# batched two-layer hypergraph convolution block with layer normalisation and residual

A Trainium2 kernel in raw Bass, and a series of changes to it. Each change is traced through the code, then its result is given.

For each batch the kernel normalises `x`, turns `adj` into a 0/1 incidence, and runs six matmul stages A to F: nodes to edges and back, `w1t`, then `w2t`, edges and back, before adding the residual and `b2`. Operands are split into `HI` and `LO` parts so that low-precision matmuls keep accuracy. TensorE writes every stage into `acc_ring`, a ring of eight PSUM banks addressed by `place`, and the Scalar and Vector engines drain it. GpSimd adds residuals and prepares weight parts, and the sync queue issues loads, transposes and stores. Counting semaphores order the engines, and the first batches use unrolled opening code that also computes a beta-times-`w2t` row and the first degrees in two of the banks.

## The inputs

The reference program's inputs, by name, type and shape:

~~~text
x: float32 [8, 1024, 256]
adj: float32 [8, 1024, 1024]
L0_gnn_W1: float32 [512, 256]
L0_gnn_b1: float32 [512]
L0_gnn_gamma: float32 [512]
L0_gnn_beta: float32 [512]
L0_gnn_W2: float32 [256, 512]
L0_gnn_b2: float32 [256]
~~~

## The kernel

This version passes the check below. Parts that the changes do not touch are left out, as marked.

~~~python
from contextlib import ExitStack
import concourse.bass as bass
from concourse import mybir
ALU = mybir.AluOpType
ACT = mybir.ActivationFunctionType
RMAX = bass.bass_isa.ReduceOp.max
F32 = mybir.dt.float32
F16 = mybir.dt.float16
BF16 = mybir.dt.bfloat16
U32 = mybir.dt.uint32
P = 128
BANK = 512
HI, LO = 0, 1
H0_SCALE = 2.0 ** 8
PT_SCALE = 2.0 ** -7
W_SCALE = 2.0 ** 8
ZN_SCALE = 2.0 ** 4
XW_SCALE = 2.0 ** -7
BIAS_ROOM = 2.0 ** -8
TINY = 2.0 ** -100
LEAST = 2.0 ** -126
EXPONENT = 0x7F800000
EPS = 1e-5
class Batch:
    def __init__(self, loop, offset):
        self.loop, self.offset, self.slot = loop, offset, offset % 2
    def next(self, k):
        return Batch(self.loop, self.offset + k)
    def index(self):
        return self.loop + self.offset
    def count(self, per_batch, more):
        return self.loop * per_batch + (self.offset * per_batch + more)
def wait_reuse(eng, sem, value):
    if not (isinstance(value, int) and value <= 0):
        eng.wait_ge(sem, value)
def hypergraph_block(nc, x, adj, first_weights, w1t, b1, gamma, beta, w2t, b2, out):
    N, C, DIN = x.shape
    DH = w1t.shape[1]
    DOUT = w2t.shape[1]
    T = C // P
    DT = DIN // P
    HT_ = DH // P
    assert C == 1024 and T == 8 and DIN == DOUT == 256 and DH == BANK and N % 2 == 0 and N >= 4
    ONE = DIN
    LO_AT = DIN + 8
    HL = LO_AT + DIN
    GROUPS = 4
    GT = T // GROUPS
    QUARTERS = 4
    QT = T // QUARTERS
    X_STEPS, Z_STEPS, N_STEPS = 11, 11, 5
    EARLY_DEGREES = (3, 5)
    Z_BEHIND = 2
    ZRING = 6
    RING = 8
    BIAS_BANK, DEGREE_BANK = 7, 6
    WPARTS = 3
    CT_FIRST = 6
    PER_BATCH = 5 * T + 4
    with ExitStack() as ctx:
        def sb(name, shape, dt=F32):
            return ctx.enter_context(nc.sbuf_tensor(name, shape, dt))
        def sem(name):
            return ctx.enter_context(nc.semaphore(name))
        adj_in = sb("adj_in", [P, T, C])
        inc = sb("incidence", [P, 2, T, C], BF16)
        inc_t = sb("incidence_t", [P, 2, T, T, P], BF16)
        x_in = sb("x_in", [P, T, DIN])
# ... lines 69 to 106 left out
        acc_ring = ctx.enter_context(nc.psum_tensor("acc", [P, RING, BANK], F32))
        def place(stage, b, i):
            first = isinstance(b.loop, int) and b.offset == 0
            opening = isinstance(b.loop, int) and b.offset < 2
            last = isinstance(b.loop, int) and b.offset == N - 1
            k = b.offset
            if stage == "A":
                at = (0, 2 * T + 4)[k] if opening else 8 * T + PER_BATCH * (k - 2)
            elif stage == "B":
                at = T if first else 4 * T + 4 + PER_BATCH * (k - 1)
            elif stage == "C":
                at = T + 4 if first else 6 * T + PER_BATCH * (k - 1)
            elif stage == "D":
                at = 3 * T + 4 + PER_BATCH * k - (T if last else 0)
            elif stage == "E":
                at = 5 * T + PER_BATCH * k - (T + 4 if last else 0)
            else:
                at = 7 * T + PER_BATCH * k - (2 * T + 4 if last else 0)
            return (at + i) % RING
        def bank(stage, b, i):
            return acc_ring[:, place(stage, b, i), :]
        def u_tile(b, t):
            return res[:, b.slot, t, :] if b.offset < 2 else u[:, t // GT % 2, t % GT, :]
        def u_group(b, g):
            return res[:, b.slot, GT * g:GT * (g + 1), :] if b.offset < 2 else u[:, g % 2, :, :]
        def counts(b, half):
            at = place("A", b, T // 2 * half)
            return acc_ring[:, at:at + T // 2, ONE]
        x_loaded = sem("x_loaded")
        w_loaded = sem("w_loaded")
        adj_loaded = [sem(f"adj_loaded{q}") for q in range(QUARTERS)]
        x_first = sem("x_first")
        weights_loaded = sem("weights_loaded")
        w1_loaded = sem("w1_loaded")
        rows_loaded = sem("rows_loaded")
        stored = [sem(f"stored{q}") for q in range(QUARTERS)]
        ones_set = sem("ones_set")
        max_here = sem("max_here")
        max_all = sem("max_all")
        bias_step = sem("bias_step")
        w1_scale = sem("w1_scale")
        w2_scale = sem("w2_scale")
        x_half = sem("x_half")
        z_half = sem("z_half")
        col_loaded = sem("col_loaded")
        col_step = sem("col_step")
# ... lines 153 to 198 left out
        def rows(ap, b):
            if isinstance(b.loop, int):
                part = ap[b.offset:b.offset + 1]
            else:
                part = ap[bass.ds(b.index(), 1)]
            return part.rearrange("b (p t) d -> p (b t) d", t=T)
        block = ctx.enter_context(nc.Block())
        @block.sync
        def _(sp):
            def load_x(b):
                if 1 <= b.offset <= 2:
                    sp.wait_ge(x_added, b.count(T, 0))
                else:
                    wait_reuse(sp, res_ready, b.count(T, 0))
                sp.dma_start(x_in[:, :, :], rows(x, b)).then_inc(x_loaded, 16)
            def load_adj(b, q):
                wait_reuse(sp, inc_ready, b.count(T, QT * (q + 1) - T))
                sp.dma_start(adj_in[:, QT * q:QT * (q + 1), :],
                             rows(adj, b)[:, QT * q:QT * (q + 1), :]).then_inc(adj_loaded[q], 16)
            def load_edge_weights(b):
                if b.offset > 1:
                    sp.wait_ge(deg_done, b.count(T, 0))
                if isinstance(b.loop, int):
                    first = adj[b.offset:b.offset + 1, 0, :]
                else:
                    first = adj[bass.ds(b.index(), 1), 0, :]
                sp.dma_start(edge_w[:, :], first.to_broadcast([P, C])).then_inc(w_loaded, 16)
            def transpose_inc(b, q):
                ts = slice(QT * q, QT * (q + 1))
                sp.dma_start_transpose(inc_t[:, b.slot, ts, :, :].rearrange("p a k c -> p (a k) c"),
                                       inc[:, b.slot, ts, :].rearrange("p a e -> p (a e)"))\
                    .then_inc(inc_t_ready[q], 16)
            def transpose_z(b, q):
                slot = QT * q % ZRING
                sp.dma_start_transpose(zt[:, QT * q:QT * (q + 1), :, :].rearrange("p a k c -> p (a k) c"),
                                       zs[:, slot:slot + QT, :, :].rearrange("p a b h -> p (a b h)"))\
                    .then_inc(zt_ready[q], 16)
            def store(b, q):
                ts = slice(QT * q, QT * (q + 1))
                sp.dma_start(rows(out, b)[:, ts, :], res[:, b.slot, ts, :]).then_inc(stored[q], 16)
            def step(b, load=True, turn_h=True, turn_z=True):
                if turn_h:
                    load_edge_weights(b.next(2))
                for q in range(QUARTERS):
                    if turn_z:
                        sp.wait_ge(zs_ready, b.count(T, T + QT * (q + 1)))
                    if turn_h and q == QUARTERS - 1:
                        sp.wait_ge(inc_ready, b.count(QUARTERS, 3 * QUARTERS) * QT)
                    if turn_z and not turn_h:
                        transpose_z(b.next(1), q)
                        continue
                    sp.wait_ge(out_ready, b.count(QUARTERS, q + 1) * QT)
                    store(b, q)
                    if turn_z:
                        transpose_z(b.next(1), q)
                if turn_z and not turn_h:
                    for q in range(QUARTERS):
                        sp.wait_ge(out_ready, b.count(QUARTERS, q + 1) * QT)
                        store(b, q)
                if turn_h:
                    for q in range(QUARTERS):
                        transpose_inc(b.next(2), q)
                if load:
                    load_x(b.next(3))
                    for q in range(QUARTERS):
                        load_adj(b.next(3), q)
            b0, nxt = Batch(0, 0), Batch(0, 1)
            x_rows = rows(x, b0)
            sp.dma_start(x_in[:, 0:T // 2, :], x_rows[:, 0:T // 2, :]).then_inc(x_first, 16)
            sp.dma_start(x_in[:, T // 2:T, :], x_rows[:, T // 2:T, :]).then_inc(x_loaded, 16)
            for q in range(QUARTERS):
                load_adj(b0, q)
            sp.dma_start(gb[:, 1, :], beta).then_inc(weights_loaded, 16)
            sp.dma_start(gb[:, 0, :], gamma).then_inc(weights_loaded, 16)
            sp.dma_start(w_col[:, 0, :], first_weights).then_inc(col_loaded, 16)
            sp.dma_start(w1f, w1t.rearrange("(t p) h -> p t h", p=P)).then_inc(w1_loaded, 16)
            sp.dma_start(w2f, w2t.rearrange("(t p) o -> p t o", p=P)).then_inc(w2_loaded, 16)
            sp.dma_start(b2_row[:, :], b2.to_broadcast([P, DOUT])).then_inc(b2_loaded, 16)
            for q in range(2):
                sp.wait_ge(inc_ready, QT * (q + 1))
                transpose_inc(b0, q)
            load_x(nxt)
            for q in range(2, QUARTERS):
                sp.wait_ge(inc_ready, QT * (q + 1))
                transpose_inc(b0, q)
            for q in range(QUARTERS):
                load_adj(nxt, q)
            sp.dma_start(b1_row[:, :], b1.to_broadcast([P, DH])).then_inc(rows_loaded, 16)
            load_edge_weights(nxt)
            for q in range(QUARTERS - 1):
                sp.wait_ge(inc_ready, T + QT * (q + 1))
                transpose_inc(nxt, q)
            sp.wait_ge(inc_ready, 2 * T)
            transpose_inc(nxt, QUARTERS - 1)
            for q in range(QUARTERS):
                sp.wait_ge(zs_ready, QT * (q + 1))
                transpose_z(b0, q)
            load_x(Batch(0, 2))
# ... lines 297 to 303 left out
            for q in range(QUARTERS):
                sp.wait_ge(stored[q], 16 * N)
        @block.gpsimd
        def _(pool):
            nc.gpsimd.memset(h0[:, :, ONE:ONE + 1], 1.0).then_inc(ones_set, 1)
            def add_h0(b):
                for t in range(T):
                    pool.wait_ge(u_ready, b.count(T, t + 1))
                    nc.gpsimd.tensor_tensor(x_in[:, t, :], x_in[:, t, :], u_tile(b, t), ALU.add).then_inc(x_added, 1)
                pool.wait_ge(x_added, b.count(T, T))
            def add_b2(b):
                for t in range(T):
                    if t % QT == 0:
                        wait_reuse(pool, stored[t // QT], b.count(16, -16))
                    nc.gpsimd.tensor_tensor(res[:, b.slot, t, :], x_in[:, t, :], b2_row[:, :],
                                            ALU.add).then_inc(res_ready, 1)
            pool.wait_ge(weights_loaded, 32)
            for ht in range(HT_):
                last = nc.gpsimd.tensor_copy(beta_cols[:, ht, :], gb[:, 1, ht:ht + 1].to_broadcast([P, P]))
            last.then_inc(beta_ready, 1)
            pool.wait_ge(max_here, 1)
            nc.gpsimd.partition_all_reduce(wall[:, 0:2], wm[:, 0:2], P, RMAX).then_inc(max_all, 1)
            pool.wait_ge(w_hi, 1)
            pool.wait_ge(x_step, 2 * X_STEPS)
            nc.gpsimd.tensor_tensor(w1s[:, :, LO, :], w1f, w1s[:, :, HI, :], ALU.subtract).then_inc(w_ready, 1)
            pool.wait_ge(c_drained, T // 2)
            for t in range(T):
                nc.gpsimd.tensor_tensor(res[:, 1, t, :], x_in[:, t, :], res[:, 1, t, :], ALU.add).then_inc(x_added, 1)
            pool.wait_ge(w_hi, 2)
            nc.gpsimd.tensor_tensor(w2s[:, :, LO, :], gf, w2s[:, :, HI, :], ALU.subtract).then_inc(w_ready, 1)
            pool.wait_ge(x_added, 2 * T)
            add_h0(Batch(0, 2))
            pool.wait_ge(b2_loaded, 16)
            for slot in range(2):
                for t in range(T):
                    nc.gpsimd.tensor_tensor(res[:, slot, t, :], res[:, slot, t, :], b2_row[:, :],
                                            ALU.add).then_inc(res_ready, 1)
            add_b2(Batch(0, 2))
            for n in range(1, N - 2):
                add_h0(Batch(0, n + 2))
                add_b2(Batch(0, n + 2))
        @block.tensor
        def _(pe):
            def first_stage_a():
                b = Batch(0, 0)
                order = [(ct, et) for ct in range(CT_FIRST) for et in range(T)]
                order += [(ct, et) for et in range(T) for ct in range(CT_FIRST, T)]
                pe.wait_ge(ones_set, 1)
                for ct, et in order:
                    if et == 0:
                        pe.wait_ge(inc_ready, ct + 1)
                        pe.wait_ge(h0_ready, ct // GT + 1)
                    acc = bank("A", b, et)
                    cols = slice(P * et, P * (et + 1))
                    nc.tensor.matmul(acc[:, 0:ONE + 1], inc[:, b.slot, ct, cols], h0[:, ct, 0:ONE + 1],
                                     start=(ct == 0), stop=False)
                    last = nc.tensor.matmul(acc[:, 0:DIN], inc[:, b.slot, ct, cols], h0[:, ct, LO_AT:HL],
                                            start=False, stop=(ct == T - 1))
                    if ct == T - 1:
                        last.then_inc(a_done, 1)
            def bias_times_w2():
                pe.wait_ge(beta_ready, 1)
                pe.wait_ge(w2_loaded, 16)
                for ht in range(HT_):
                    last = nc.tensor.matmul(acc_ring[:, BIAS_BANK, 0:DOUT], beta_cols[:, ht, :], w2f[:, ht, :],
                                            start=(ht == 0), stop=(ht == HT_ - 1))
                last.then_inc(bias_done, 1)
            def first_degrees():
                pe.wait_ge(col_step, 5)
                for ct in range(T):
                    for et in range(T):
                        last = nc.tensor.matmul(acc_ring[:, DEGREE_BANK, WPARTS * ct:WPARTS * (ct + 1)],
                                                inc_t[:, 0, ct, et, :], w_part[:, et, :],
                                                start=(et == 0), stop=(et == T - 1))
                last.then_inc(first_degree, 1)
            def first_stage_b():
                b = Batch(0, 0)
                for half in range(2):
                    if half == 1:
                        bias_times_w2()
                    for q in (2 * half, 2 * half + 1):
                        pe.wait_ge(inc_t_ready[q], 16)
                    if half == 1:
                        first_degrees()
                    for et in range(T):
                        if half == 0:
                            pe.wait_ge(t1_ready, max(et + 1, 2))
                        for dt in range(DT):
                            acc = bank("B", b, 2 * half + dt)
                            for part in (HI, LO):
                                last = nc.tensor.matmul(acc[:, :], edge[:, et, part, P * dt:P * (dt + 1)],
                                                        inc_t[:, b.slot, 4 * half:4 * (half + 1), et, :],
                                                        start=(et == 0 and part == HI), stop=(et == T - 1 and part == LO))
                            if et == T - 1:
                                last.then_inc(b_done, 1)
            def stage_a(b):
                opening = isinstance(b.loop, int) and b.offset < 2
                pe.wait_ge(inc_ready, b.count(T, T))
                pe.wait_ge(h0_ready, b.count(GROUPS, GROUPS))
                for et in range(T):
                    if opening:
                        pe.wait_ge(c_drained, et + 1)
                    else:
                        pe.wait_ge(out_ready, b.next(-2).count(T, et + 1))
                    acc = bank("A", b, et)
                    cols = slice(P * et, P * (et + 1))
                    for ct in range(T):
                        nc.tensor.matmul(acc[:, 0:ONE + 1], inc[:, b.slot, ct, cols], h0[:, ct, 0:ONE + 1],
                                         start=(ct == 0), stop=False)
                        last = nc.tensor.matmul(acc[:, 0:DIN], inc[:, b.slot, ct, cols], h0[:, ct, LO_AT:HL],
                                                start=False, stop=(ct == T - 1))
                    last.then_inc(a_done, 1)
            def stage_b(b):
                for j in range(4):
# ... lines 418 to 424 left out
                    for et in range(T):
                        if j == 0:
                            pe.wait_ge(t1_ready, b.count(T, et + 1))
                        for part in (HI, LO):
                            last = nc.tensor.matmul(acc[:, :], edge[:, et, part, P * dt:P * (dt + 1)],
                                                    inc_t[:, b.slot, 4 * half:4 * (half + 1), et, :],
                                                    start=(et == 0 and part == HI), stop=(et == T - 1 and part == LO))
                    last.then_inc(b_done, 1)
            def stage_c(b):
                if isinstance(b.loop, int) and b.offset == 0:
                    pe.wait_ge(w_ready, 1)
                for t in range(T):
                    pe.wait_ge(pt_ready, b.count(4, 2 * (t // 4 + 1)))
                    if isinstance(b.loop, int) and b.offset == 0 and place("C", b, t) == DEGREE_BANK:
                        pe.wait_ge(deg_read, 1)
                    if isinstance(b.loop, int) and b.offset == 0 and place("C", b, t) == BIAS_BANK:
                        pe.wait_ge(bias_read, 1)
                    if not (isinstance(b.loop, int) and b.offset == 0):
                        pe.wait_ge(t2_ready, b.next(-1).count(T, t + 1))
                    acc = bank("C", b, t)
                    k = 0
                    for dt in range(DT):
                        for left, right in ((HI, HI), (HI, LO), (LO, HI)):
                            last = nc.tensor.matmul(acc[:, :], pt[:, dt, left, P * t:P * (t + 1)],
                                                    w1s[:, dt, right, :], start=(k == 0), stop=(k == 3 * DT - 1))
                            k += 1
                    last.then_inc(c_done, 1)
            def stage_d(b):
                final = isinstance(b.loop, int) and b.offset == N - 1
                if isinstance(b.loop, int) and b.offset == 0:
                    pe.wait_ge(w_ready, 2)
                for t in range(T):
                    if final:
# ... lines 458 to 464 left out
                    for ht in range(HT_):
                        for left, right in ((HI, HI), (HI, LO), (LO, HI)):
                            last = nc.tensor.matmul(acc[:, 0:DOUT], zt[:, t, HT_ * left + ht, :],
                                                    w2s[:, ht, right, :], start=(k == 0), stop=(k == 3 * HT_ - 1))
                            k += 1
                    last.then_inc(d_done, 1)
            def stage_e(b):
                final = isinstance(b.loop, int) and b.offset == N - 1
                for et in range(T):
# ... lines 474 to 480 left out
                    for ct in range(T):
                        if et == 0:
                            pe.wait_ge(xw_ready, b.count(T, ct + 1))
                        for part in (HI, LO):
                            last = nc.tensor.matmul(acc[:, 0:DOUT], inc[:, b.slot, ct, P * et:P * (et + 1)],
                                                    xw[:, ct, part, :],
                                                    start=(ct == 0 and part == HI), stop=(ct == T - 1 and part == LO))
                    last.then_inc(e_done, 1)
            def stage_f(b):
                final = isinstance(b.loop, int) and b.offset == N - 1
                for ct in range(T):
                    if final:
                        pe.wait_ge(t2_ready, b.count(T, ct + 1))
                    else:
                        pe.wait_ge(c_drained, b.next(1).count(T, ct + 1))
                    acc = bank("F", b, ct)
                    for et in range(T):
                        if ct == 0:
                            pe.wait_ge(t2_ready, b.count(T, et + 1))
                        for part in (HI, LO):
                            last = nc.tensor.matmul(acc[:, 0:DOUT], inc_t[:, b.slot, ct, et, :],
                                                    edge[:, et, part, :],
                                                    start=(et == 0 and part == HI), stop=(et == T - 1 and part == LO))
                    last.then_inc(f_done, 1)
            first_stage_a()
            first_stage_b()
            stage_c(Batch(0, 0))
            stage_a(Batch(0, 1))
            for n in range(N - 2):
                stage_d(Batch(0, n))
                stage_b(Batch(0, n + 1))
                stage_e(Batch(0, n))
                stage_c(Batch(0, n + 1))
                stage_f(Batch(0, n))
                stage_a(Batch(0, n + 2))
            stage_d(Batch(0, N - 2))
            stage_b(Batch(0, N - 1))
# ... lines 518 to 524 left out
        def _(act):
            def copy(o, i, **kw):
                return nc.scalar.activation(o, i, ACT.Copy, **kw)
            def root_x(b):
                act.wait_ge(x_step, b.count(X_STEPS, 4))
                nc.scalar.activation(x_ln[:, 1, :], x_ln[:, 0, :], ACT.Sqrt).then_inc(x_step, 1)
            def h0_tiles(b, g):
                if g == 0:
                    act.wait_ge(x_step, b.count(X_STEPS, X_STEPS))
                relu_tiles(b, g)
            def relu_tiles(b, g):
                if b.offset > 1:
                    act.wait_ge(x_added, b.count(T, GT * (g - 1)))
                    act.wait_ge(h0_ready, b.count(GROUPS, g - 1))
                for i in range(GT):
                    t = GT * g + i
                    nc.scalar.activation(u_tile(b, t), x_in[:, t, :], ACT.Relu, scale=x_ln[:, 4, t:t + 1],
                                         bias=x_ln[:, 6, t:t + 1]).then_inc(u_ready, 1)
            def h0_hi_part(b, g):
                act.wait_ge(u_ready, b.count(T, GT * (g + 1)))
                if g == 0:
                    wait_reuse(act, a_done, b.count(T, 0))
                copy(h0[:, GT * g:GT * (g + 1), 0:DIN], u_group(b, g), scale=H0_SCALE).then_inc(h0_hi, 1)
            def z_split(b, t):
                if t == 0 and b.offset == 0:
                    act.wait_ge(z_half, Z_STEPS)
                elif t == (T // 2 if b.offset == 0 else 0):
                    act.wait_ge(z_step, b.count(Z_STEPS, Z_STEPS))
                if t % QT == 0:
                    if t >= ZRING:
# ... lines 555 to 560 left out
            def drain_b(b, j):
                act.wait_ge(b_done, b.count(4, j + 1))
                if j == 0:
                    wait_reuse(act, c_done, b.count(T, 0))
                dt, half = j % 2, j // 2
                copy(pt[:, dt, HI, BANK * half:BANK * (half + 1)], bank("B", b, j), scale=PT_SCALE).then_inc(pt_hi, 1)
            def phase_b(b, bx):
                drain_b(b, 0)
# ... lines 569 to 583 left out
            def z_relu_tile(b, t):
                act.wait_ge(c_drained, b.count(T, t + 1))
                nc.scalar.activation(z[:, t, :], z[:, t, :], ACT.Relu).then_inc(z_relu, 1)
            def root_z(b):
                act.wait_ge(z_step, b.count(Z_STEPS, 4))
                nc.scalar.activation(z_ln[:, 1, :], z_ln[:, 0, :], ACT.Sqrt).then_inc(z_step, 1)
            def phase_c(b):
                for t in range(T):
                    z_relu_tile(b, t)
                root_z(b)
                for t in range(T):
                    z_split(b, t)
            def phase_d(b):
                for t in range(T):
                    act.wait_ge(xf_ready, b.count(T, t + 1))
                    copy(xw[:, t, HI, :], xf[:, t % 2, :]).then_inc(xw_hi, 1)
            def phase_e(b):
                if isinstance(b.loop, int) and b.offset == N - 1:
                    act.wait_ge(f_done, b.count(T, 0))
                else:
                    act.wait_ge(b_done, b.count(4, 8))
                for et in range(T):
                    act.wait_ge(e_done, b.count(T, et + 1))
                    copy(edge[:, et, HI, :], bank("E", b, et)[:, 0:DOUT], scale=be[:, b.slot, et:et + 1]).then_inc(t2_hi, 1)
            def t1_hi_part(b, et):
                act.wait_ge(be_step, b.count(4, 2 * (et // (T // 2)) + 2))
                copy(edge[:, et, HI, :], bank("A", b, et)[:, 0:DIN], scale=be[:, b.slot, et:et + 1]).then_inc(t1_hi, 1)
            def phase_a(b):
                act.wait_ge(f_done, b.count(T, -T))
                for et in range(T):
                    t1_hi_part(b, et)
# ... lines 615 to 617 left out
            act.wait_ge(x_half, 4)
            nc.scalar.activation(x_ln[:, 1, 0:T // 2], x_ln[:, 0, 0:T // 2], ACT.Sqrt).then_inc(x_half, 1)
            act.wait_ge(x_half, X_STEPS)
            for g in range(GROUPS // 2):
                relu_tiles(b0, g)
                h0_hi_part(b0, g)
            act.wait_ge(x_step, 4)
            nc.scalar.activation(x_ln[:, 1, T // 2:T], x_ln[:, 0, T // 2:T], ACT.Sqrt).then_inc(x_step, 1)
            act.wait_ge(x_step, X_STEPS)
            for g in range(GROUPS // 2, GROUPS):
                relu_tiles(b0, g)
                h0_hi_part(b0, g)
            act.wait_ge(weights_loaded, 32)
            act.wait_ge(w2_loaded, 16)
            for ht in range(HT_):
                last = copy(gf[:, ht, :], w2f[:, ht, :], scale=gb[:, 0, ht:ht + 1])
            last.then_inc(gamma_w2, 1)
            for et in range(T):
                t1_hi_part(b0, et)
            act.wait_ge(w1_scale, 5)
            copy(w1s[:, :, HI, :], w1f, scale=wr[:, 2:3])
            copy(w1f, w1f, scale=wr[:, 2:3]).then_inc(w_hi, 1)
            root_x(b1_)
            drain_b(b0, 0)
            drain_b(b0, 1)
# ... lines 643 to 650 left out
            z_relu_tile(b0, 1)
            copy(gf, gf, scale=wr[:, 3:4]).then_inc(w_hi, 1)
            for t in range(2, T // 2 + 1):
                z_relu_tile(b0, t)
            act.wait_ge(z_half, 4)
            nc.scalar.activation(z_ln[:, 1, 0:T // 2], z_ln[:, 0, 0:T // 2], ACT.Sqrt).then_inc(z_half, 1)
            for t in range(T // 2 + 1, T):
                z_relu_tile(b0, t)
# ... lines 659 to 687 left out
        def _(dve):
            V = nc.vector
# ... lines 690 to 703 left out
            def inverse_root(ln, step_sem, b, steps, scale, ts=slice(0, T)):
                s, root, y, tmp, rstd = (ln[:, i, ts] for i in range(5))
                dve.wait_ge(step_sem, b.count(steps, 5))
                V.reciprocal(y, root).then_inc(step_sem, 1)
                dve.wait_ge(step_sem, b.count(steps, 6))
                V.tensor_tensor(tmp, y, y, ALU.mult).then_inc(step_sem, 1)
                dve.wait_ge(step_sem, b.count(steps, 7))
                V.tensor_tensor(tmp, tmp, s, ALU.mult).then_inc(step_sem, 1)
                dve.wait_ge(step_sem, b.count(steps, 8))
                V.tensor_scalar(tmp, tmp, -0.5 * scale, 1.5 * scale, ALU.mult, ALU.add).then_inc(step_sem, 1)
                dve.wait_ge(step_sem, b.count(steps, 9))
                V.tensor_tensor(rstd, tmp, y, ALU.mult).then_inc(step_sem, 1)
                dve.wait_ge(step_sem, b.count(steps, 10))
                V.scalar_tensor_tensor(out=ln[:, 6, ts], in0=ln[:, 5, ts], scalar=-1.0, in1=rstd, op0=ALU.mult,
                                       op1=ALU.mult).then_inc(step_sem, 1)
            def x_stats(b):
                dve.wait_ge(x_loaded, b.count(16, 16))
                for t in range(T):
                    V.bn_stats(stat[:, t, :], x_in[:, t, :]).then_inc(x_stat, 1)
                variance(x_ln, x_stat, x_step, b, X_STEPS, DIN)
            def h0_lo(b, g):
                dve.wait_ge(h0_hi, b.count(GROUPS, g + 1))
                ts = slice(GT * g, GT * (g + 1))
                V.scalar_tensor_tensor(out=h0[:, ts, LO_AT:HL], in0=u_group(b, g), scalar=H0_SCALE,
                                       in1=h0[:, ts, 0:DIN], op0=ALU.mult, op1=ALU.subtract).then_inc(h0_ready, 1)
            def incidence(b, q):
                dve.wait_ge(adj_loaded[q], b.count(16, 16))
                if q == 0:
                    wait_reuse(dve, e_done, b.count(T, -T))
                for ct in range(QT * q, QT * (q + 1)):
                    V.tensor_scalar(inc[:, b.slot, ct, :], adj_in[:, ct, :], 0.0, None,
                                    ALU.not_equal).then_inc(inc_ready, 1)
            def degree(b, ct):
                if ct == 0:
                    dve.wait_ge(w_loaded, b.count(16, 0))
                    dve.wait_ge(inc_ready, b.count(T, T))
                wait_reuse(dve, deg_done, b.count(T, ct))
                V.scalar_tensor_tensor(out=junk[:, :], in0=inc[:, b.slot, ct, :], scalar=1.0, in1=edge_w[:, :],
                                       op0=ALU.mult, op1=ALU.mult,
                                       accum_out=deg[:, ct:ct + 1]).then_inc(deg_done, 1)
# ... lines 744 to 757 left out
            def second_degree_factor(b):
                V.tensor_scalar(dn2[:, b.slot, :], dn_tmp[:, 2, :], wr[:, 5:6], None, ALU.mult).then_inc(dn_step, 1)
            def b_lo(b, j):
                dve.wait_ge(pt_hi, b.count(4, j + 1))
                dt, half = j % 2, j // 2
                cols = slice(BANK * half, BANK * (half + 1))
                V.scalar_tensor_tensor(out=pt[:, dt, LO, cols], in0=bank("B", b, j), scalar=PT_SCALE,
                                       in1=pt[:, dt, HI, cols], op0=ALU.mult, op1=ALU.subtract).then_inc(pt_ready, 1)
# ... lines 766 to 786 left out
            def drain_c(b, t):
                dve.wait_ge(c_done, b.count(T, t + 1))
                V.scalar_tensor_tensor(out=z[:, t, :], in0=bank("C", b, t)[:, :], scalar=dn1[:, b.slot, t:t + 1],
                                       in1=b1_row[:, :], op0=ALU.mult, op1=ALU.add).then_inc(c_drained, 1)
            def z_stats(b, t):
                dve.wait_ge(z_relu, b.count(T, t + 1))
                V.bn_stats(stat[:, t, :], z[:, t, :]).then_inc(z_stat, 1)
            def phase_c(b):
                for t in range(T + 1):
                    if t < T:
                        if t == 0:
                            dve.wait_ge(dn_step, b.count(N_STEPS, N_STEPS))
                            wait_reuse(dve, d_done, b.count(T, 0))
                        drain_c(b, t)
                    if t >= 1:
                        z_stats(b, t - 1)
                variance(z_ln, z_stat, z_step, b, Z_STEPS, DH)
            def z_lo(b, t):
                dve.wait_ge(zs_hi, b.count(T, t + 1))
                V.tensor_tensor(zs[:, t % ZRING, LO, :], z[:, t, :], zs[:, t % ZRING, HI, :],
                                ALU.subtract).then_inc(zs_ready, 1)
            def phase_d(b, bd=None):
                def add_bias(t):
                    dve.wait_ge(d_done, b.count(T, t + 1))
                    if t >= 2:
                        dve.wait_ge(xw_ready, b.count(T, t - 1))
                    V.scalar_tensor_tensor(out=xf[:, t % 2, :], in0=bank("D", b, t)[:, 0:DOUT], scalar=XW_SCALE,
                                           in1=bw_row[:, :], op0=ALU.mult, op1=ALU.add).then_inc(xf_ready, 1)
                def xw_lo(t):
                    dve.wait_ge(xw_hi, b.count(T, t + 1))
                    V.tensor_tensor(xw[:, t, LO, :], xf[:, t % 2, :], xw[:, t, HI, :],
                                    ALU.subtract).then_inc(xw_ready, 1)
                for t in range(T):
                    add_bias(t)
# ... lines 821 to 825 left out
            def phase_e(b, bd):
                for et in range(T):
                    dve.wait_ge(t2_hi, b.count(T, et + 1))
                    V.scalar_tensor_tensor(out=edge[:, et, LO, :], in0=bank("E", b, et)[:, 0:DOUT],
                                           scalar=be[:, b.slot, et:et + 1], in1=edge[:, et, HI, :],
                                           op0=ALU.mult, op1=ALU.subtract).then_inc(t2_ready, 1)
                    ct = et + len(EARLY_DEGREES)
                    if bd is not None and ct < T:
                        degree(bd, ct)
                    if bd is not None and ct == T:
                        node_inverse(bd)
            def phase_f(b, bi, bz):
                if bz is not None:
                    inverse_root(z_ln, z_step, bz, Z_STEPS, ZN_SCALE)
                for ct in range(T):
# ... lines 841 to 849 left out
                    if bz is not None and ct >= Z_BEHIND:
                        z_lo(bz, ct - Z_BEHIND)
            def edge_inverse(b, half):
                hs = slice(T // 2 * half, T // 2 * (half + 1))
                dve.wait_ge(a_done, b.count(T, T // 2 * (half + 1)))
                V.tensor_scalar(be_cnt[:, hs], counts(b, half), 1.0, None, ALU.max).then_inc(be_step, 1)
                dve.wait_ge(be_step, b.count(4, 2 * half + 1))
                V.reciprocal(be[:, b.slot, hs], be_cnt[:, hs]).then_inc(be_step, 1)
            def t1_lo_part(b, et):
                dve.wait_ge(t1_hi, b.count(T, et + 1))
                V.scalar_tensor_tensor(out=edge[:, et, LO, :], in0=bank("A", b, et)[:, 0:DIN],
                                       scalar=be[:, b.slot, et:et + 1], in1=edge[:, et, HI, :],
                                       op0=ALU.mult, op1=ALU.subtract).then_inc(t1_ready, 1)
            def phase_a(b, bz):
                for et in range(T):
                    if et % (T // 2) == 0:
                        edge_inverse(b, et // (T // 2))
                    if et < Z_BEHIND:
                        z_lo(bz, T - Z_BEHIND + et)
                    t1_lo_part(b, et)
            def split_weights():
                dve.wait_ge(col_loaded, 16)
                V.tensor_copy(w_part[:, :, 0], w_col[:, 0, :]).then_inc(col_step, 1)
                for k in range(1, WPARTS):
                    dve.wait_ge(col_step, 2 * k - 1)
                    V.tensor_tensor(w_col[:, k, :], w_col[:, k - 1, :], w_part[:, :, k - 1],
                                    ALU.subtract).then_inc(col_step, 1)
                    dve.wait_ge(col_step, 2 * k)
                    V.tensor_copy(w_part[:, :, k], w_col[:, k, :]).then_inc(col_step, 1)
            def largest(i, src):
                return V.tensor_reduce(wm[:, i:i + 1], src, mybir.AxisListType.XY, ALU.max,
                                       apply_absolute_value=True)
            def factor(i, step_sem, power):
                dve.wait_ge(max_all, 1)
                V.tensor_scalar(wall[:, i:i + 1], wall[:, i:i + 1], TINY, None, ALU.max).then_inc(step_sem, 1)
                dve.wait_ge(step_sem, 1)
                V.tensor_scalar(wp[:, i:i + 1].bitcast(U32), wall[:, i:i + 1].bitcast(U32), EXPONENT, None,
                                ALU.bitwise_and).then_inc(step_sem, 1)
                dve.wait_ge(step_sem, 2)
                V.reciprocal(wr[:, i:i + 1], wp[:, i:i + 1]).then_inc(step_sem, 1)
                V.tensor_scalar(wr[:, 4 + i:5 + i], wp[:, i:i + 1], power, None, ALU.mult).then_inc(step_sem, 1)
                dve.wait_ge(step_sem, 4)
                V.tensor_scalar(wr[:, 2 + i:3 + i], wr[:, i:i + 1], W_SCALE, None, ALU.mult).then_inc(step_sem, 1)
# ... lines 893 to 904 left out
            h0_lo(b0, 0)
            variance(x_ln, x_stat, x_step, b0, X_STEPS, DIN, upper)
            h0_lo(b0, 1)
            inverse_root(x_ln, x_step, b0, X_STEPS, 1.0, upper)
            incidence(b0, 1)
            h0_lo(b0, 2)
            incidence(b0, 2)
            h0_lo(b0, 3)
            incidence(b0, 3)
            for g in range(GROUPS):
                ts = slice(GT * g, GT * (g + 1))
                V.tensor_tensor(res[:, 0, ts, :], x_in[:, ts, :], res[:, 0, ts, :], ALU.add).then_inc(x_added, GT)
            split_weights()
            dve.wait_ge(w1_loaded, 16)
            largest(0, w1f)
            dve.wait_ge(gamma_w2, 1)
            largest(1, gf).then_inc(max_here, 1)
            for half in range(2):
                edge_inverse(b0, half)
                for et in range(T // 2 * half, T // 2 * (half + 1)):
                    t1_lo_part(b0, et)
            factor(0, w1_scale, 1.0 / (H0_SCALE * PT_SCALE * W_SCALE))
            x_stats(nxt)
            inverse_root(x_ln, x_step, nxt, X_STEPS, 1.0)
            b_lo(b0, 0)
            b_lo(b0, 1)
            dve.wait_ge(bias_done, 1)
            largest(2, acc_ring[:, BIAS_BANK:BIAS_BANK + 1, 0:DOUT]).then_inc(bias_step, 1)
            V.tensor_copy(bw_row[:, :], acc_ring[:, BIAS_BANK, 0:DOUT]).then_inc(bias_read, 1)
            dve.wait_ge(bias_step, 1)
            V.scalar_tensor_tensor(out=wall[:, 1:2], in0=wm[:, 2:3], scalar=BIAS_ROOM, in1=wall[:, 1:2],
                                   op0=ALU.mult, op1=ALU.max).then_inc(bias_step, 1)
            dve.wait_ge(bias_step, 2)
            factor(1, w2_scale, 1.0 / (ZN_SCALE * W_SCALE * XW_SCALE))
            incidence(nxt, 0)
            h0_lo(nxt, 0)
            dve.wait_ge(first_degree, 1)
            V.tensor_reduce(deg[:, :], acc_ring[:, DEGREE_BANK, 0:WPARTS * T].rearrange("p (t k) -> p t k", k=WPARTS),
                            mybir.AxisListType.X, ALU.add).then_inc(deg_done, T)
            dve.wait_ge(deg_done, T)
            dve.sem_inc(deg_read, 1)
# ... lines 946 to 983 left out
            dve.wait_ge(w2_scale, 5)
            dve.wait_ge(bias_read, 1)
            V.tensor_scalar(bw_row[:, :], bw_row[:, :], wr[:, 1:2], ZN_SCALE * W_SCALE * XW_SCALE,
                            ALU.mult, ALU.mult).then_inc(bias_step, 1)
            second_degree_factor(b0)
            z_lo(b0, 4)
# ... lines 990 to 1015 left out
def kernel(x, adj, L0_gnn_W1, L0_gnn_b1, L0_gnn_gamma, L0_gnn_beta, L0_gnn_W2, L0_gnn_b2):
# ... lines 1017 to 1031 left out
    ins = [nc.dram_tensor(name, a.shape, mybir.dt.from_np(a.dtype), kind="ExternalInput").ap()
           for name, a in arrays.items()]
    out = nc.dram_tensor("out", arrays["x"].shape, F32, kind="ExternalOutput").ap()
# ... lines 1035 to 1037 left out
~~~

## The check

Each version is built for the chip and then run in the instruction-level simulator with its race detector on. The run must end, and the outputs must be finite and agree with the reference within bounds. A version can fail by a data race (a PSUM bank conflict among them), a semaphore race, a deadlock, NaN or inf, wrong values, a read of memory that it has not written, or a refusal by the build. The simulator fills memory that was never written with NaN and refuses most reads of bytes that still belong to an earlier tile.

## Change 1, to the kernel above

~~~diff
--- before.py
+++ after.py
@@ -502,6 +502,7 @@
                                                     edge[:, et, part, :],
                                                     start=(et == 0 and part == HI), stop=(et == T - 1 and part == LO))
                     last.then_inc(f_done, 1)
+            bias_times_w2()
             first_stage_a()
             first_stage_b()
             stage_c(Batch(0, 0))
@@ -627,7 +628,7 @@
             for g in range(GROUPS // 2, GROUPS):
                 relu_tiles(b0, g)
                 h0_hi_part(b0, g)
-            act.wait_ge(weights_loaded, 32)
+            act.wait_ge(weights_loaded, 16)
             act.wait_ge(w2_loaded, 16)
             for ht in range(HT_):
                 last = copy(gf[:, ht, :], w2f[:, ht, :], scale=gb[:, 0, ht:ht + 1])
~~~

The change adds a `bias_times_w2()` call ahead of `first_stage_a()`, keeps the call in `first_stage_b`, and lowers the Scalar engine's wait on `weights_loaded` from 32 to 16. Two things are to be checked: whether `gb[:, 0, :]` has fully landed when that wait passes, and whether `bias_done` at 1 means that `BIAS_BANK` holds the finished bias sums while the Vector engine reads it.

`sp.dma_start(gb[:, 1, :], beta)` and `sp.dma_start(gb[:, 0, :], gamma)` each end in `.then_inc(weights_loaded, 16)` with no wait between them, so the semaphore runs to 32 and gamma is issued second. The Trainium skill (DMA: Bandwidth & Descriptors) states that the 16 counts come from engines that finish independently, and that two transfers in flight on one semaphore can mix counts. A wait for 16 passes on beta's counts alone, on a mixture, or after both. Gamma need not have landed when this wait passes. The version breaks at this wait.

`bias_done` now counts to 2. The early call fills bank 7, `first_stage_a` overwrites it at et = 7, and the second call writes it again. `dve.wait_ge(bias_done, 1)` passes on the early call, and `b_lo(b0, 1)` ahead of it covers TensorE only through half 0, so the read races the second call. That fault comes later: the Vector engine first passes `dve.wait_ge(gamma_w2, 1)`, posted behind the Scalar copy.

Verdict: it fails with a semaphore race.

Result: the version failed with a semaphore race.

~~~text
SemaphoreRace: Activation (I-6071) waits for semaphore $107 weights_loaded >= 16, which can be met by SP (I-58) (incremented it to 16) and also by SP (I-59) (incremented it to 32): on hardware the wait may pass after either.
~~~

## Change 2, to the kernel above

~~~diff
--- before.py
+++ after.py
@@ -53,7 +53,8 @@
     Z_BEHIND = 2
     ZRING = 6
     RING = 8
-    BIAS_BANK, DEGREE_BANK = 7, 6
+    DEGREE_BANK = 6
+    BIAS_AT = LO_AT
     WPARTS = 3
     CT_FIRST = 6
     PER_BATCH = 5 * T + 4
@@ -129,6 +130,7 @@
             return res[:, b.slot, t, :] if b.offset < 2 else u[:, t // GT % 2, t % GT, :]
         def u_group(b, g):
             return res[:, b.slot, GT * g:GT * (g + 1), :] if b.offset < 2 else u[:, g % 2, :, :]
+        bias_sums = acc_ring[:, 6:8, BIAS_AT:BIAS_AT + P]
         def counts(b, half):
             at = place("A", b, T // 2 * half)
             return acc_ring[:, at:at + T // 2, ONE]
@@ -137,6 +139,7 @@
         adj_loaded = [sem(f"adj_loaded{q}") for q in range(QUARTERS)]
         x_first = sem("x_first")
         weights_loaded = sem("weights_loaded")
+        beta_loaded = sem("beta_loaded")
         w1_loaded = sem("w1_loaded")
         rows_loaded = sem("rows_loaded")
         stored = [sem(f"stored{q}") for q in range(QUARTERS)]
@@ -266,13 +269,13 @@
             x_rows = rows(x, b0)
             sp.dma_start(x_in[:, 0:T // 2, :], x_rows[:, 0:T // 2, :]).then_inc(x_first, 16)
             sp.dma_start(x_in[:, T // 2:T, :], x_rows[:, T // 2:T, :]).then_inc(x_loaded, 16)
+            sp.dma_start(w2f, w2t.rearrange("(t p) o -> p t o", p=P)).then_inc(w2_loaded, 16)
+            sp.dma_start(gb[:, 1, :], beta).then_inc(beta_loaded, 16)
             for q in range(QUARTERS):
                 load_adj(b0, q)
-            sp.dma_start(gb[:, 1, :], beta).then_inc(weights_loaded, 16)
             sp.dma_start(gb[:, 0, :], gamma).then_inc(weights_loaded, 16)
             sp.dma_start(w_col[:, 0, :], first_weights).then_inc(col_loaded, 16)
             sp.dma_start(w1f, w1t.rearrange("(t p) h -> p t h", p=P)).then_inc(w1_loaded, 16)
-            sp.dma_start(w2f, w2t.rearrange("(t p) o -> p t o", p=P)).then_inc(w2_loaded, 16)
             sp.dma_start(b2_row[:, :], b2.to_broadcast([P, DOUT])).then_inc(b2_loaded, 16)
             for q in range(2):
                 sp.wait_ge(inc_ready, QT * (q + 1))
@@ -317,7 +320,7 @@
                         wait_reuse(pool, stored[t // QT], b.count(16, -16))
                     nc.gpsimd.tensor_tensor(res[:, b.slot, t, :], x_in[:, t, :], b2_row[:, :],
                                             ALU.add).then_inc(res_ready, 1)
-            pool.wait_ge(weights_loaded, 32)
+            pool.wait_ge(beta_loaded, 16)
             for ht in range(HT_):
                 last = nc.gpsimd.tensor_copy(beta_cols[:, ht, :], gb[:, 1, ht:ht + 1].to_broadcast([P, P]))
             last.then_inc(beta_ready, 1)
@@ -364,9 +367,10 @@
             def bias_times_w2():
                 pe.wait_ge(beta_ready, 1)
                 pe.wait_ge(w2_loaded, 16)
-                for ht in range(HT_):
-                    last = nc.tensor.matmul(acc_ring[:, BIAS_BANK, 0:DOUT], beta_cols[:, ht, :], w2f[:, ht, :],
-                                            start=(ht == 0), stop=(ht == HT_ - 1))
+                for half in range(2):
+                    for ht in range(HT_):
+                        last = nc.tensor.matmul(bias_sums[:, half, :], beta_cols[:, ht, :],
+                                                w2f[:, ht, P * half:P * (half + 1)], start=(ht == 0), stop=(ht == HT_ - 1))
                 last.then_inc(bias_done, 1)
             def first_degrees():
                 pe.wait_ge(col_step, 5)
@@ -379,8 +383,6 @@
             def first_stage_b():
                 b = Batch(0, 0)
                 for half in range(2):
-                    if half == 1:
-                        bias_times_w2()
                     for q in (2 * half, 2 * half + 1):
                         pe.wait_ge(inc_t_ready[q], 16)
                     if half == 1:
@@ -437,7 +439,6 @@
                     pe.wait_ge(pt_ready, b.count(4, 2 * (t // 4 + 1)))
                     if isinstance(b.loop, int) and b.offset == 0 and place("C", b, t) == DEGREE_BANK:
                         pe.wait_ge(deg_read, 1)
-                    if isinstance(b.loop, int) and b.offset == 0 and place("C", b, t) == BIAS_BANK:
                         pe.wait_ge(bias_read, 1)
                     if not (isinstance(b.loop, int) and b.offset == 0):
                         pe.wait_ge(t2_ready, b.next(-1).count(T, t + 1))
@@ -502,6 +503,7 @@
                                                     edge[:, et, part, :],
                                                     start=(et == 0 and part == HI), stop=(et == T - 1 and part == LO))
                     last.then_inc(f_done, 1)
+            bias_times_w2()
             first_stage_a()
             first_stage_b()
             stage_c(Batch(0, 0))
@@ -627,7 +629,7 @@
             for g in range(GROUPS // 2, GROUPS):
                 relu_tiles(b0, g)
                 h0_hi_part(b0, g)
-            act.wait_ge(weights_loaded, 32)
+            act.wait_ge(weights_loaded, 16)
             act.wait_ge(w2_loaded, 16)
             for ht in range(HT_):
                 last = copy(gf[:, ht, :], w2f[:, ht, :], scale=gb[:, 0, ht:ht + 1])
@@ -914,7 +916,6 @@
             for g in range(GROUPS):
                 ts = slice(GT * g, GT * (g + 1))
                 V.tensor_tensor(res[:, 0, ts, :], x_in[:, ts, :], res[:, 0, ts, :], ALU.add).then_inc(x_added, GT)
-            split_weights()
             dve.wait_ge(w1_loaded, 16)
             largest(0, w1f)
             dve.wait_ge(gamma_w2, 1)
@@ -924,13 +925,14 @@
                 for et in range(T // 2 * half, T // 2 * (half + 1)):
                     t1_lo_part(b0, et)
             factor(0, w1_scale, 1.0 / (H0_SCALE * PT_SCALE * W_SCALE))
+            split_weights()
             x_stats(nxt)
             inverse_root(x_ln, x_step, nxt, X_STEPS, 1.0)
             b_lo(b0, 0)
             b_lo(b0, 1)
             dve.wait_ge(bias_done, 1)
-            largest(2, acc_ring[:, BIAS_BANK:BIAS_BANK + 1, 0:DOUT]).then_inc(bias_step, 1)
-            V.tensor_copy(bw_row[:, :], acc_ring[:, BIAS_BANK, 0:DOUT]).then_inc(bias_read, 1)
+            largest(2, bias_sums).then_inc(bias_step, 1)
+            V.tensor_copy(bw_row[:, :].rearrange("p (a o) -> p a o", o=P), bias_sums).then_inc(bias_read, 1)
             dve.wait_ge(bias_step, 1)
             V.scalar_tensor_tensor(out=wall[:, 1:2], in0=wm[:, 2:3], scalar=BIAS_ROOM, in1=wall[:, 1:2],
                                    op0=ALU.mult, op1=ALU.max).then_inc(bias_step, 1)
~~~

The change computes the bias product before `first_stage_a()` into `bias_sums`, spare columns of banks 6 and 7, with earlier loads, a separate `beta_loaded` and a later `split_weights()`. Two things are to be checked: whether `bias_sums` keeps its values through `first_stage_a` until `bias_read`, and whether the `first_degrees` writes to `DEGREE_BANK` are kept apart from the Vector engine's reads of `bias_sums`.

`bias_sums` is `acc_ring[:, 6:8, BIAS_AT:BIAS_AT + P]` with `BIAS_AT` = 256 + 8, so it occupies columns 264 to 391 of banks 6 and 7. `first_stage_a` writes columns 0 to 256, and its `start=(ct == 0)` clears written-bits, not data. `first_stage_b` uses banks 0 to 3, `first_degrees` columns 0 to 23 of bank 6, and `stage_c` enters bank 6 at t = 2 behind `pe.wait_ge(bias_read, 1)`. The bytes survive.

The Vector read follows `dve.wait_ge(bias_done, 1)`, posted before `first_stage_a`. Its last link to TensorE is `b_lo(b0, 1)`, which through `pt_hi` covers `b_done` at 2, the end of half 0. `first_degrees` comes in half 1 and waits for `inc_t_ready` and `col_step` at 5, all five counts posted before the read. The Vector engine awaits `first_degree` after the read, and TensorE first awaits `bias_read` in `stage_c`. So `largest(2, bias_sums)` and the degree matmuls can be in bank 6 together. The Trainium skill (PSUM — Partial Sum Buffer) makes that a collision on the chip even at disjoint columns.

Verdict: it fails with a data race.

Result: the version failed with a data race.

~~~text
PsumBankConflict: PSUM bank conflict (core 0): DVE READ(acc) and the earlier PE WRITE(acc) both use PSUM bank 6, partitions 0-31, and nothing orders them: the earlier instruction is PE instruction #232 and engine DVE is only synchronized with PE instructions through #168. Two engines may not access one 2048-byte PSUM bank within the same 32-partition quadrant at the same time, reads included and whether or not their bytes overlap (here partitions 0-127 on PE and 0-127 on DVE): the bank is one single-ported RAM per partition and the hardware does not arbitrate. On trn2 the NEFF runs to completion and NRT reports TRAINIUM_NC_ERROR_TYPE_PSUM_COLLISION (NRT_EXEC_COMPLETED_WITH_ERR, code 1004), a colliding read can return corrupted data and a colliding Activation or DVE write is mostly dropped; measured for every pairing of a PE write, an Activation read or write and a DVE read or write in one block, clean across quadrants and across banks. Order the two with a semaphore wait, or put them on different banks. (neuron-cc's scheduler fences such pairs, in a pass concourse does not run; Tile serializes the accesses to each PSUM bank.)
[cut]
~~~

## Change 3, to the kernel above

~~~diff
--- before.py
+++ after.py
@@ -326,11 +326,12 @@
             pool.wait_ge(w_hi, 1)
             pool.wait_ge(x_step, 2 * X_STEPS)
             nc.gpsimd.tensor_tensor(w1s[:, :, LO, :], w1f, w1s[:, :, HI, :], ALU.subtract).then_inc(w_ready, 1)
-            pool.wait_ge(c_drained, T // 2)
+            pool.wait_ge(inc_ready, 2 * T)
+            pool.wait_ge(w_hi, 2)
+            nc.gpsimd.tensor_tensor(w2s[:, :, LO, :], gf, w2s[:, :, HI, :], ALU.subtract).then_inc(w_ready, 1)
+            pool.wait_ge(z_half, Z_STEPS)
             for t in range(T):
                 nc.gpsimd.tensor_tensor(res[:, 1, t, :], x_in[:, t, :], res[:, 1, t, :], ALU.add).then_inc(x_added, 1)
-            pool.wait_ge(w_hi, 2)
-            nc.gpsimd.tensor_tensor(w2s[:, :, LO, :], gf, w2s[:, :, HI, :], ALU.subtract).then_inc(w_ready, 1)
             pool.wait_ge(x_added, 2 * T)
             add_h0(Batch(0, 2))
             pool.wait_ge(b2_loaded, 16)
~~~

The change moves GpSimd's `w2s` low-part subtraction ahead of its `res[:, 1]` additions, and replaces the `c_drained` wait with waits on `inc_ready` and `z_half`. Two things are to be checked: whether `z_half` can reach `Z_STEPS` without any engine first needing the delayed `x_added` increments, and whether every earlier access to `res[:, 1]` is ordered before the in-place additions.

The Scalar engine posts one `z_half` count with its `Sqrt`, after `act.wait_ge(z_half, 4)`; `inverse_root` adds six more behind the fifth, making 11. Ahead of that `Sqrt` stand `z_relu_tile(b0, t)` through t = 4, which need `c_drained` at 5. Batch 0's `stage_c` behind them waits for `w_ready` at 1, `pt_ready`, `deg_read` and `bias_read`, not `x_added`. `load_x(nxt)` needs `x_added` at 8, which the Vector engine posts as four times `GT` = 2. `load_x(Batch(0, 2))` needs 16 but stands behind every `load_adj(nxt, q)` and `transpose_inc(nxt, q)`, and behind `transpose_z(b0, q)`, whose `zs_ready` needs `z_split` to pass its own wait for `z_half` at 11. `relu_tiles` waits only when `b.offset > 1`. `w_hi` at 2 follows `z_relu_tile(b0, 1)`. TensorE's `stage_a(Batch(0, 1))` awaits `inc_ready` at 16 anyway, ahead of `stage_d`, which awaits `w_ready` at 2. No circle forms.

`res[:, 1]` is written by batch 1's `relu_tiles` and read through `u_group` by `h0_hi_part` and `h0_lo`. The deleted line ordered the additions behind `c_drained` at `T // 2` = 4. The new wait includes a count issued after `c_drained` reached 5, so it contains that ordering. `pool.wait_ge(x_added, 2 * T)` still precedes `add_h0(Batch(0, 2))`.

Verdict: it passes the check.

Result: the version passed the check.

## Change 4, to the kernel above

~~~diff
--- before.py
+++ after.py
@@ -53,7 +53,8 @@
     Z_BEHIND = 2
     ZRING = 6
     RING = 8
-    BIAS_BANK, DEGREE_BANK = 7, 6
+    BIAS_BANK, DEGREE_BANK = 6, 5
+    BIAS_AT = LO_AT
     WPARTS = 3
     CT_FIRST = 6
     PER_BATCH = 5 * T + 4
@@ -129,6 +130,7 @@
             return res[:, b.slot, t, :] if b.offset < 2 else u[:, t // GT % 2, t % GT, :]
         def u_group(b, g):
             return res[:, b.slot, GT * g:GT * (g + 1), :] if b.offset < 2 else u[:, g % 2, :, :]
+        bias_sums = acc_ring[:, BIAS_BANK:BIAS_BANK + 2, BIAS_AT:BIAS_AT + P]
         def counts(b, half):
             at = place("A", b, T // 2 * half)
             return acc_ring[:, at:at + T // 2, ONE]
@@ -137,6 +139,7 @@
         adj_loaded = [sem(f"adj_loaded{q}") for q in range(QUARTERS)]
         x_first = sem("x_first")
         weights_loaded = sem("weights_loaded")
+        beta_loaded = sem("beta_loaded")
         w1_loaded = sem("w1_loaded")
         rows_loaded = sem("rows_loaded")
         stored = [sem(f"stored{q}") for q in range(QUARTERS)]
@@ -266,13 +269,13 @@
             x_rows = rows(x, b0)
             sp.dma_start(x_in[:, 0:T // 2, :], x_rows[:, 0:T // 2, :]).then_inc(x_first, 16)
             sp.dma_start(x_in[:, T // 2:T, :], x_rows[:, T // 2:T, :]).then_inc(x_loaded, 16)
+            sp.dma_start(w2f, w2t.rearrange("(t p) o -> p t o", p=P)).then_inc(w2_loaded, 16)
+            sp.dma_start(gb[:, 1, :], beta).then_inc(beta_loaded, 16)
             for q in range(QUARTERS):
                 load_adj(b0, q)
-            sp.dma_start(gb[:, 1, :], beta).then_inc(weights_loaded, 16)
             sp.dma_start(gb[:, 0, :], gamma).then_inc(weights_loaded, 16)
             sp.dma_start(w_col[:, 0, :], first_weights).then_inc(col_loaded, 16)
             sp.dma_start(w1f, w1t.rearrange("(t p) h -> p t h", p=P)).then_inc(w1_loaded, 16)
-            sp.dma_start(w2f, w2t.rearrange("(t p) o -> p t o", p=P)).then_inc(w2_loaded, 16)
             sp.dma_start(b2_row[:, :], b2.to_broadcast([P, DOUT])).then_inc(b2_loaded, 16)
             for q in range(2):
                 sp.wait_ge(inc_ready, QT * (q + 1))
@@ -317,7 +320,7 @@
                         wait_reuse(pool, stored[t // QT], b.count(16, -16))
                     nc.gpsimd.tensor_tensor(res[:, b.slot, t, :], x_in[:, t, :], b2_row[:, :],
                                             ALU.add).then_inc(res_ready, 1)
-            pool.wait_ge(weights_loaded, 32)
+            pool.wait_ge(beta_loaded, 16)
             for ht in range(HT_):
                 last = nc.gpsimd.tensor_copy(beta_cols[:, ht, :], gb[:, 1, ht:ht + 1].to_broadcast([P, P]))
             last.then_inc(beta_ready, 1)
@@ -502,6 +505,7 @@
                                                     edge[:, et, part, :],
                                                     start=(et == 0 and part == HI), stop=(et == T - 1 and part == LO))
                     last.then_inc(f_done, 1)
+            bias_times_w2()
             first_stage_a()
             first_stage_b()
             stage_c(Batch(0, 0))
@@ -627,7 +631,7 @@
             for g in range(GROUPS // 2, GROUPS):
                 relu_tiles(b0, g)
                 h0_hi_part(b0, g)
-            act.wait_ge(weights_loaded, 32)
+            act.wait_ge(weights_loaded, 16)
             act.wait_ge(w2_loaded, 16)
             for ht in range(HT_):
                 last = copy(gf[:, ht, :], w2f[:, ht, :], scale=gb[:, 0, ht:ht + 1])
@@ -914,7 +918,6 @@
             for g in range(GROUPS):
                 ts = slice(GT * g, GT * (g + 1))
                 V.tensor_tensor(res[:, 0, ts, :], x_in[:, ts, :], res[:, 0, ts, :], ALU.add).then_inc(x_added, GT)
-            split_weights()
             dve.wait_ge(w1_loaded, 16)
             largest(0, w1f)
             dve.wait_ge(gamma_w2, 1)
~~~

The change renumbers the bias and degree banks, defines `bias_sums`, loads `w2f` and beta earlier, adds an early `bias_times_w2()` call beside the existing one, and removes a `split_weights()` call. Two things are to be checked: whether `col_step` still reaches the 5 that `first_degrees` awaits, and whether `BIAS_BANK` holds finished bias sums whenever `bias_done` lets the Vector engine read it.

`split_weights` posts `col_step` once for its first `tensor_copy` and twice for each of k = 1 and k = 2, the 5 that `pe.wait_ge(col_step, 5)` asks for. The diff deletes that call, so `first_degrees` loses its counts and would park. This fault is met second: under `if half == 1:` the call `bias_times_w2()` is issued before `first_degrees()`, and the Vector engine's bias read needs nothing from `first_degrees`.

`bias_times_w2` still writes `acc_ring[:, BIAS_BANK, 0:DOUT]`, columns 0 to 255 of bank 6, and now runs twice. The early call raises `bias_done` to 1. `first_stage_a` at et = 6 overwrites those columns, and the second call writes them again and raises the count to 2. `dve.wait_ge(bias_done, 1)` passes on the first count. `b_lo(b0, 1)` ahead of it reaches TensorE only to `b_done` at 2, the end of half 0. Nothing orders `largest(2, acc_ring[:, BIAS_BANK:BIAS_BANK + 1, 0:DOUT])` against the second call's four matmuls, so read and write race in bank 6.

Verdict: it fails with a data race.

Result: the version failed with a data race.

~~~text
PsumBankConflict: PSUM bank conflict (core 0): DVE READ(acc) and the earlier PE WRITE(acc) both use PSUM bank 6, partitions 0-31, and nothing orders them: the earlier instruction is PE instruction #168 and engine DVE is only synchronized with PE instructions through #164. Two engines may not access one 2048-byte PSUM bank within the same 32-partition quadrant at the same time, reads included and whether or not their bytes overlap (here partitions 0-127 on PE and 0-127 on DVE): the bank is one single-ported RAM per partition and the hardware does not arbitrate. On trn2 the NEFF runs to completion and NRT reports TRAINIUM_NC_ERROR_TYPE_PSUM_COLLISION (NRT_EXEC_COMPLETED_WITH_ERR, code 1004), a colliding read can return corrupted data and a colliding Activation or DVE write is mostly dropped; measured for every pairing of a PE write, an Activation read or write and a DVE read or write in one block, clean across quadrants and across banks. Order the two with a semaphore wait, or put them on different banks. (neuron-cc's scheduler fences such pairs, in a pass concourse does not run; Tile serializes the accesses to each PSUM bank.)
[cut]
~~~

## Change 5, to the kernel above

~~~diff
--- before.py
+++ after.py
@@ -627,7 +627,7 @@
             for g in range(GROUPS // 2, GROUPS):
                 relu_tiles(b0, g)
                 h0_hi_part(b0, g)
-            act.wait_ge(weights_loaded, 32)
+            act.wait_ge(weights_loaded, 16)
             act.wait_ge(w2_loaded, 16)
             for ht in range(HT_):
                 last = copy(gf[:, ht, :], w2f[:, ht, :], scale=gb[:, 0, ht:ht + 1])
@@ -914,7 +914,6 @@
             for g in range(GROUPS):
                 ts = slice(GT * g, GT * (g + 1))
                 V.tensor_tensor(res[:, 0, ts, :], x_in[:, ts, :], res[:, 0, ts, :], ALU.add).then_inc(x_added, GT)
-            split_weights()
             dve.wait_ge(w1_loaded, 16)
             largest(0, w1f)
             dve.wait_ge(gamma_w2, 1)
~~~

The change lowers the Scalar engine's wait on `weights_loaded` from 32 to 16 and removes the `split_weights()` call that precedes the Vector engine's wait on `w1_loaded`. Two things are to be checked: whether `gb[:, 0, :]` has fully landed when the Scalar engine's wait passes, and whether `col_step` reaches the 5 that `first_degrees` waits for.

Beta goes to `gb[:, 1, :]` and gamma to `gb[:, 0, :]` by two transfers issued back to back, each with `.then_inc(weights_loaded, 16)`. The total is 32, and gamma is the later one. Each transfer's 16 counts arrive separately as its engines finish, and no wait separates the two. `act.wait_ge(weights_loaded, 16)` therefore passes after beta alone, on some counts of each, or after both. `w2_loaded` belongs to another transfer, and the Scalar engine waits for it only after this wait. `gb[:, 0, :]` need not have landed when the wait for 16 passes, and different counts can meet it, so this wait is a semaphore race.

`split_weights` posts `col_step` 1 + 2 × 2 = 5 times, and the diff deletes the call. `first_degrees` then stands at `pe.wait_ge(col_step, 5)` without those counts, a second fault. It is met later: TensorE reaches it after half 0, which needs `t1_ready` at 8. The Vector engine posts those counts only past `dve.wait_ge(gamma_w2, 1)`, and `gamma_w2` comes after the Scalar wait.

Verdict: it fails with a semaphore race.

Result: the version failed with a semaphore race.

~~~text
SemaphoreRace: Activation (I-6065) waits for semaphore $107 weights_loaded >= 16, which can be met by SP (I-58) (incremented it to 16) and also by SP (I-59) (incremented it to 32): on hardware the wait may pass after either.
~~~

## Change 6, to the kernel above

~~~diff
--- before.py
+++ after.py
@@ -53,7 +53,8 @@
     Z_BEHIND = 2
     ZRING = 6
     RING = 8
-    BIAS_BANK, DEGREE_BANK = 7, 6
+    BIAS_BANK, DEGREE_BANK = 6, 5
+    BIAS_AT = LO_AT
     WPARTS = 3
     CT_FIRST = 6
     PER_BATCH = 5 * T + 4
@@ -129,6 +130,7 @@
             return res[:, b.slot, t, :] if b.offset < 2 else u[:, t // GT % 2, t % GT, :]
         def u_group(b, g):
             return res[:, b.slot, GT * g:GT * (g + 1), :] if b.offset < 2 else u[:, g % 2, :, :]
+        bias_sums = acc_ring[:, BIAS_BANK:BIAS_BANK + 2, BIAS_AT:BIAS_AT + P]
         def counts(b, half):
             at = place("A", b, T // 2 * half)
             return acc_ring[:, at:at + T // 2, ONE]
@@ -137,6 +139,7 @@
         adj_loaded = [sem(f"adj_loaded{q}") for q in range(QUARTERS)]
         x_first = sem("x_first")
         weights_loaded = sem("weights_loaded")
+        beta_loaded = sem("beta_loaded")
         w1_loaded = sem("w1_loaded")
         rows_loaded = sem("rows_loaded")
         stored = [sem(f"stored{q}") for q in range(QUARTERS)]
@@ -266,13 +269,13 @@
             x_rows = rows(x, b0)
             sp.dma_start(x_in[:, 0:T // 2, :], x_rows[:, 0:T // 2, :]).then_inc(x_first, 16)
             sp.dma_start(x_in[:, T // 2:T, :], x_rows[:, T // 2:T, :]).then_inc(x_loaded, 16)
+            sp.dma_start(w2f, w2t.rearrange("(t p) o -> p t o", p=P)).then_inc(w2_loaded, 16)
+            sp.dma_start(gb[:, 1, :], beta).then_inc(beta_loaded, 16)
             for q in range(QUARTERS):
                 load_adj(b0, q)
-            sp.dma_start(gb[:, 1, :], beta).then_inc(weights_loaded, 16)
             sp.dma_start(gb[:, 0, :], gamma).then_inc(weights_loaded, 16)
             sp.dma_start(w_col[:, 0, :], first_weights).then_inc(col_loaded, 16)
             sp.dma_start(w1f, w1t.rearrange("(t p) h -> p t h", p=P)).then_inc(w1_loaded, 16)
-            sp.dma_start(w2f, w2t.rearrange("(t p) o -> p t o", p=P)).then_inc(w2_loaded, 16)
             sp.dma_start(b2_row[:, :], b2.to_broadcast([P, DOUT])).then_inc(b2_loaded, 16)
             for q in range(2):
                 sp.wait_ge(inc_ready, QT * (q + 1))
@@ -317,7 +320,7 @@
                         wait_reuse(pool, stored[t // QT], b.count(16, -16))
                     nc.gpsimd.tensor_tensor(res[:, b.slot, t, :], x_in[:, t, :], b2_row[:, :],
                                             ALU.add).then_inc(res_ready, 1)
-            pool.wait_ge(weights_loaded, 32)
+            pool.wait_ge(beta_loaded, 16)
             for ht in range(HT_):
                 last = nc.gpsimd.tensor_copy(beta_cols[:, ht, :], gb[:, 1, ht:ht + 1].to_broadcast([P, P]))
             last.then_inc(beta_ready, 1)
@@ -364,9 +367,10 @@
             def bias_times_w2():
                 pe.wait_ge(beta_ready, 1)
                 pe.wait_ge(w2_loaded, 16)
-                for ht in range(HT_):
-                    last = nc.tensor.matmul(acc_ring[:, BIAS_BANK, 0:DOUT], beta_cols[:, ht, :], w2f[:, ht, :],
-                                            start=(ht == 0), stop=(ht == HT_ - 1))
+                for half in range(2):
+                    for ht in range(HT_):
+                        last = nc.tensor.matmul(bias_sums[:, half, :], beta_cols[:, ht, :],
+                                                w2f[:, ht, P * half:P * (half + 1)], start=(ht == 0), stop=(ht == HT_ - 1))
                 last.then_inc(bias_done, 1)
             def first_degrees():
                 pe.wait_ge(col_step, 5)
@@ -379,8 +383,6 @@
             def first_stage_b():
                 b = Batch(0, 0)
                 for half in range(2):
-                    if half == 1:
-                        bias_times_w2()
                     for q in (2 * half, 2 * half + 1):
                         pe.wait_ge(inc_t_ready[q], 16)
                     if half == 1:
@@ -435,10 +437,10 @@
                     pe.wait_ge(w_ready, 1)
                 for t in range(T):
                     pe.wait_ge(pt_ready, b.count(4, 2 * (t // 4 + 1)))
+                    if isinstance(b.loop, int) and b.offset == 0 and place("C", b, t) == BIAS_BANK:
+                        pe.wait_ge(bias_read, 1)
                     if isinstance(b.loop, int) and b.offset == 0 and place("C", b, t) == DEGREE_BANK:
                         pe.wait_ge(deg_read, 1)
-                    if isinstance(b.loop, int) and b.offset == 0 and place("C", b, t) == BIAS_BANK:
-                        pe.wait_ge(bias_read, 1)
                     if not (isinstance(b.loop, int) and b.offset == 0):
                         pe.wait_ge(t2_ready, b.next(-1).count(T, t + 1))
                     acc = bank("C", b, t)
@@ -502,6 +504,7 @@
                                                     edge[:, et, part, :],
                                                     start=(et == 0 and part == HI), stop=(et == T - 1 and part == LO))
                     last.then_inc(f_done, 1)
+            bias_times_w2()
             first_stage_a()
             first_stage_b()
             stage_c(Batch(0, 0))
@@ -627,7 +630,7 @@
             for g in range(GROUPS // 2, GROUPS):
                 relu_tiles(b0, g)
                 h0_hi_part(b0, g)
-            act.wait_ge(weights_loaded, 32)
+            act.wait_ge(weights_loaded, 16)
             act.wait_ge(w2_loaded, 16)
             for ht in range(HT_):
                 last = copy(gf[:, ht, :], w2f[:, ht, :], scale=gb[:, 0, ht:ht + 1])
@@ -914,7 +917,6 @@
             for g in range(GROUPS):
                 ts = slice(GT * g, GT * (g + 1))
                 V.tensor_tensor(res[:, 0, ts, :], x_in[:, ts, :], res[:, 0, ts, :], ALU.add).then_inc(x_added, GT)
-            split_weights()
             dve.wait_ge(w1_loaded, 16)
             largest(0, w1f)
             dve.wait_ge(gamma_w2, 1)
@@ -924,13 +926,14 @@
                 for et in range(T // 2 * half, T // 2 * (half + 1)):
                     t1_lo_part(b0, et)
             factor(0, w1_scale, 1.0 / (H0_SCALE * PT_SCALE * W_SCALE))
+            split_weights()
             x_stats(nxt)
             inverse_root(x_ln, x_step, nxt, X_STEPS, 1.0)
             b_lo(b0, 0)
             b_lo(b0, 1)
             dve.wait_ge(bias_done, 1)
-            largest(2, acc_ring[:, BIAS_BANK:BIAS_BANK + 1, 0:DOUT]).then_inc(bias_step, 1)
-            V.tensor_copy(bw_row[:, :], acc_ring[:, BIAS_BANK, 0:DOUT]).then_inc(bias_read, 1)
+            largest(2, bias_sums).then_inc(bias_step, 1)
+            V.tensor_copy(bw_row[:, :].rearrange("p (a o) -> p a o", o=P), bias_sums).then_inc(bias_read, 1)
             dve.wait_ge(bias_step, 1)
             V.scalar_tensor_tensor(out=wall[:, 1:2], in0=wm[:, 2:3], scalar=BIAS_ROOM, in1=wall[:, 1:2],
                                    op0=ALU.mult, op1=ALU.max).then_inc(bias_step, 1)
~~~

The change computes the bias product before `first_stage_a()` into `bias_sums`, spare columns of banks 6 and 7, moves degrees to bank 5, loads `w2f` and beta earlier, and runs `split_weights()` later. Two things are to be checked: whether `bias_sums` stays intact from `bias_times_w2` until `bias_read`, and whether `stage_c` waits for `deg_read` and `bias_read` before overwriting banks 5 to 7.

`bias_sums` covers columns 264 to 391 of banks 6 and 7, since `BIAS_AT` = `LO_AT` = 264. `bias_times_w2` opens each bank's group with `start=(ht == 0)` and posts `bias_done` once, after both halves. `first_stage_a` then writes columns 0 to 256 only, and its `start` clears written-bits, not data. `first_stage_b` uses banks 0 to 3 and `first_degrees` bank 5. Before reading, the Vector engine passes `b_lo(b0, 1)`, which through `pt_hi` implies `b_done` at 2. The Trainium skill (TensorE: Matmul & The Clock Gate) has matmuls complete in program order, so every stage A write to banks 6 and 7 is done. The sums are intact and those banks are free of TensorE.

`place("C", b, t)` is (12 + t) % 8. At t = 1 it gives bank 5, behind `deg_read`, which follows the reduction's `deg_done`. At t = 2 it gives bank 6, behind `bias_read`, posted by the copy of both halves. Bank 7 at t = 3 follows that wait. Gamma is alone on `weights_loaded`, so 16 is its full count, and the moved `split_weights()` still posts five.

Verdict: it passes the check.

Result: the version passed the check.
